# A change to a kernel

A Trainium2 kernel in Tile for eight cores. Each change is traced through the code before it is run; then its result is given, and at the end why.

## The inputs

From the reference program:

~~~python
kernel_name = 'mk_conv_preact_d2_conv_nhwc768_a0687b'
~~~

The reference program's inputs, by name, type and shape, before any split over the cores:

~~~text
x: bfloat16 [2, 48, 48, 768]
L0_conv_qkv_w: bfloat16 [768, 2304]
L0_conv_qkv_b: bfloat16 [2304]
L0_conv_proj_w: bfloat16 [768, 768]
L0_conv_proj_b: bfloat16 [768]
L0_conv_rel_pos_h: bfloat16 [95, 64]
L0_conv_rel_pos_w: bfloat16 [95, 64]
L1_conv_w1: bfloat16 [2, 8, 96, 96]
L1_conv_b1: bfloat16 [2, 8, 96]
L1_conv_w2: bfloat16 [2, 8, 96, 96]
L1_conv_b2: bfloat16 [2, 8, 96]
~~~

## The kernel

This version passes the check below.

~~~python
import numpy as np
import ml_dtypes
from concourse import mybir
import concourse.bass as bass
from concourse.libnrt import PhysicalAddress, get_dma_mask_from_physical, logical_to_physical_core_id
from concourse.kernels.custom_comms.operand import DstId, remote_transfer
ACT = mybir.ActivationFunctionType
ALU = mybir.AluOpType
AX = mybir.AxisListType
BF = mybir.dt.bfloat16
F32 = mybir.dt.float32
NB = ml_dtypes.bfloat16
NARM = 512
def input_shard_spec():
    return {"x": ("core_a", None, None, None)}
def _consts():
    c = {}
    c["ident"] = np.eye(128, dtype=np.float32).astype(NB)
    t = np.arange(2304)
    oh = np.zeros((64, 2304), np.float32)
    oh[(t // 48) % 16, t] = 1
    oh[16 + t % 48, t] = 1
    c["onehot"] = oh.astype(NB)
    g = np.zeros((128, 6, 32), np.float32)
    gt = np.zeros((32, 6, 128), np.float32)
    for cb in range(6):
        for p in range(128):
            gr = (cb * 128 + p) // 24
            g[p, cb, gr] = 1.0 / (24 * 2304)
            gt[gr, cb, p] = 1.0
    c["gmap"] = g
    c["gmapt"] = gt.astype(NB)
    a = np.zeros((96, 96), np.float32)
    for i in range(96):
        a[i, (i // 24) * 24:(i // 24) * 24 + 24] = 1.0 / (24 * 2304)
    m4 = np.zeros((96, 4), np.float32)
    for i in range(96):
        m4[i, i // 24] = 1.0 / (24 * 2304)
    c["gsel"] = m4
    n = 48
    s = 1.0 / np.sqrt(n)
    w = np.arange(n)
    kw = np.arange(25)
    th = 2 * np.pi * np.outer(w, kw) / n
    f1 = np.zeros((2, 48, 25, 2, 2))
    for h in range(2):
        f1[h, :, :, h, 0] = np.cos(th) * s
        f1[h, :, :, h, 1] = -np.sin(th) * s
    c["f1"] = f1.reshape(96, 100).astype(NB)
    th = 2 * np.pi * np.outer(w, w) / n
    co, si = np.cos(th) * s, np.sin(th) * s
    f2 = np.zeros((48, 2, 2, 48))
    f2[:, 0, 0, :] = co
    f2[:, 1, 0, :] = si
    f2[:, 0, 1, :] = -si
    f2[:, 1, 1, :] = co
    c["f2"] = f2.reshape(96, 96).astype(NB)
    ga = np.zeros((2, 48, 48, 2, 2))
    gb = np.zeros((2, 48, 48, 2, 2))
    for k in range(2):
        ga[k, :, :, k, 0] = co
        ga[k, :, :, k, 1] = si
        gb[k, :, :, k, 0] = -si
        gb[k, :, :, k, 1] = co
    c["ga"] = ga.reshape(96, 192).astype(NB)
    c["gb"] = gb.reshape(96, 192).astype(NB)
    th = 2 * np.pi * np.outer(kw, w) / n
    wt = np.full((25, 1), 2.0)
    wt[0] = wt[24] = 1.0
    im = -np.sin(th) * s * wt
    im[0] = 0
    im[24] = 0
    g1 = np.zeros((2, 25, 2, 2, 48))
    for h in range(2):
        g1[h, :, 0, h, :] = np.cos(th) * s * wt
        g1[h, :, 1, h, :] = im
    c["g1"] = g1.reshape(100, 96).astype(NB)
    sel = np.zeros((128, 64), np.float32)
    sel[:, 16:] = 1
    c["sel"] = sel.astype(NB)
    return c
LIMIT = 70.0
def kernel(tc, ins, outs):
    nc = tc.nc
    x = ins["x"]
    out = outs[0]
    xb = x.rearrange("b h w c -> (b h w) c")
    cst = {k: nc.inline_tensor(np.ascontiguousarray(v), name="k_" + k) for k, v in _consts().items()}
    qkv_w, qkv_b = ins["L0_conv_qkv_w"], ins["L0_conv_qkv_b"]
    proj_w, proj_b = ins["L0_conv_proj_w"], ins["L0_conv_proj_b"]
    w1, b1, w2, b2 = (ins["L1_conv_" + k] for k in ("w1", "b1", "w2", "b2"))
    ag = nc.dram_tensor("ag_buf", [2, 2304, 768], BF)
    rs_ = nc.sync.partition_id() % 4
    rv_ = nc.vector.partition_id() % 4
    pid0 = nc.sync.partition_id()
    mmul = nc.tensor.matmul
    def mm(o, lhsT, rhs, start=True, stop=True):
        mmul(o, lhsT=lhsT, rhs=rhs, start=start, stop=stop, skip_group_check=True)
    opener = {}
    def acc(tile_, o, lhsT, rhs, first, stop):
        key = id(tile_)
        opens = key not in opener
        m = mmul(o, lhsT=lhsT, rhs=rhs, start=opens, stop=stop, skip_group_check=True)
        if opens:
            opener[key] = (tile_, m)
        elif first:
            tc.add_manual_dep(m.ins, opener[key][1].ins.name, mybir.DependencyInfo(mybir.DependencyClass.NoSync, mybir.DependencyReason.DATA), reason="bank cleared first")
    from contextlib import ExitStack
    with ExitStack() as top:
        pa = top.enter_context(tc.sbuf_pool(name="pa", bufs=1))
        OA = [pa.tile([128, 4, 768], BF, name=f"OA{q}") for q in range(3)]
        OC = [pa.tile([128, 2, 768], BF, name=f"OC{q}") for q in range(3)]
        stg = pa.tile([128, 4, 12], F32, name="stg")
        cc = top.enter_context(tc.collective(replica_groups=[list(range(8))], shared_outs=[t[:] for t in OA + OC] + [stg[:], ag[:]], sems=13))
        def group_send(parts):
            for arm in tc.SwitchCoreId([mybir.EngineType.Pool], n=NARM):
                rank = arm.logical % 8
                base = arm.logical - rank
                g, r = rank // 4, rank % 4
                dst = [logical_to_physical_core_id(base + 4 * g + i, arm.node_id_4, trn_type="TRN2") for i in range(4)]
                ids = []
                mask = 0xffff
                for d in dst:
                    p = PhysicalAddress.from_phys(d)
                    ids.append(DstId(rid=p.rid, pnc=p.pnc))
                    mask &= get_dma_mask_from_physical(arm.pa.phys, d)
                for sem, src, to in parts:
                    cc.remote_dma_fused([remote_transfer(dst_ids=ids, dma_engine_mask=mask, remote_sem=cc.sems[sem].sem, src=src, dsts=[to(r)] * 4)])
        def cload(key, shape, dt, eng=nc.gpsimd):
            tl = pa.tile(shape, dt, name="c_" + key)
            eng.dma_start(out=tl[:], in_=cst[key][:])
            return tl
        pb = ExitStack()
        pbp = pb.enter_context(tc.sbuf_pool(name="pb", bufs=1))
        xT = pbp.tile([128, 6, 2304], BF, name="xT")
        Wr = pbp.tile([128, 6, 3, 192], BF, name="Wr")
        Wqk = pbp.tile([128, 6, 3, 2, 64], BF, name="Wqk")
        Wv = pbp.tile([128, 6, 192], BF, name="Wv")
        ident = cload("ident", [128, 128], BF, nc.scalar)
        pload = ExitStack()
        plp = pload.enter_context(tc.sbuf_pool(name="plp", bufs=1))
        xq = plp.tile([96, 24, 768], BF, name="xq")
        def xload(k):
            ds = []
            for i in range(3):
                ds.append(nc.sync.dma_start(out=xq[:, 6 * k + 2 * i:6 * k + 2 * i + 2, :], in_=xb[bass.ds((rs_ + k) % 4 * 576 + 192 * i, 192), :].rearrange("(t p) c -> p t c", p=96)))
            return ds[0]
        xload(0)
        gmap = cload("gmap", [128, 6, 32], F32, nc.scalar)
        gmapt = cload("gmapt", [32, 6, 128], BF, nc.scalar)
        xload(1)
        xload(2)
        sy = nc.sync
        qa = [[pbp.tile([128, 2304], BF, name=f"qa{h}{g}") for g in range(3)] for h in range(3)]
        ka = [pbp.tile([128, 2304], BF, name=f"ka{h}") for h in range(3)]
        V = pbp.tile([128, 18, 3, 65], BF, name="V")
        nc.gpsimd.memset(V[:, :, :, 64:65], 1.0)
        ph1 = ExitStack()
        psA = ph1.enter_context(tc.psum_pool(name="psA", bufs=5))
        psN = ph1.enter_context(tc.psum_pool(name="psN", bufs=1))
        s1p = psN.tile([128, 512], F32, name="sm")
        ones = pa.tile([128, 1], BF, name="ones")
        nc.vector.memset(ones[:], 1.0)
        warm = pa.tile([128, 1], BF, name="warm")
        nc.scalar.activation(warm[:], ones[:], ACT.Exp)
        st = pa.tile([128, 12], F32, name="st")
        wide0 = plp.tile([128, 512], BF, name="wide0")
        nc.vector.memset(wide0[:], 0.0)
        def keep0(n):
            scr = psA.tile([128, 512], F32, name="mmp")
            for _ in range(n):
                mm(scr[:], wide0[:, 0:128], wide0[:])
        keep0(9)
        def quarter(k):
            for i in range(3):
                for c3 in range(2):
                    ptf = psA.tile([128, 1024], BF, name="mmp")
                    pt = ptf[:, 0:576].rearrange("p (c t) -> p c t", c=3)
                    for c in range(3):
                        cb = 3 * c3 + c
                        for t2 in range(2):
                            nc.tensor.transpose(pt[:, c, 96 * t2:96 * t2 + 96], xq[:, 6 * k + 2 * i + t2, 128 * cb:128 * cb + 128], ident[0:96, 0:96])
                    nc.vector.tensor_copy(xT[:, 3 * c3:3 * c3 + 3, bass.ds((rv_ + k) % 4 * 576 + 192 * i, 192)], pt)
                yield i
        first = tc.manual_schedule(engines={mybir.EngineType.PE})
        first.__enter__()
        for i in quarter(0):
            sqx = plp.tile([96, 2, 768], BF, name="sqx", bufs=2)
            nc.scalar.activation(sqx[:, 0, :], xq[:, 2 * i, :], ACT.Square)
            if i < 2:
                nc.scalar.activation(sqx[:, 1, :], xq[:, 2 * i + 1, :], ACT.Square)
            else:
                nc.vector.tensor_tensor(out=sqx[:, 1, :], in0=xq[:, 5, :], in1=xq[:, 5, :], op=ALU.mult)
            for k, src in enumerate((xq[:, 2 * i:2 * i + 2, :], sqx)):
                for t2 in range(2):
                    t = 2 * i + t2
                    for cb in range(6):
                        acc(s1p, s1p[:, 6 * k + cb:6 * k + cb + 1], src[:, t2, 128 * cb:128 * cb + 128], ones[0:96, :], first=(t == 0), stop=(t == 5))
                if not k:
                    keep0(2)
        stc = nc.vector.tensor_copy(st[:], s1p[:, 0:12])
        group_send([(6, st[:], lambda r: stg[:, r, :])])
        first_x = xload(3)
        tc.add_manual_dep(first_x.ins, stc.ins.name, mybir.DependencyInfo(mybir.DependencyClass.Sync, mybir.DependencyReason.DATA), reason="statistics leave first")
        with tc.issue_after(first_x.ins):
            for cb0 in (0, 3):
                for j in range(2):
                    nc.sync.dma_start(out=Wr[:, cb0:cb0 + 3, j, :], in_=qkv_w[128 * cb0:128 * cb0 + 384, bass.ds(rs_ * 192 + 768 * j, 192)].rearrange("(cb p) m -> p cb m", p=128))
            qb_col = pa.tile([64, 3], BF, name="qb_col")
            vb_ab = pa.tile([128, 1], BF, name="vb_ab")
            vb_c = pa.tile([64, 1], BF, name="vb_c")
            sy.dma_start(out=qb_col[:], in_=qkv_b[bass.ds(rs_ * 192, 192)].rearrange("(h d) -> d h", d=64))
            sy.dma_start(out=vb_ab[:], in_=qkv_b[bass.ds(rs_ * 192 + 1536, 128)].rearrange("(d o) -> d o", o=1))
            sy.dma_start(out=vb_c[:], in_=qkv_b[bass.ds(rs_ * 192 + 1664, 64)].rearrange("(d o) -> d o", o=1))
            rpn = pa.tile([95, 2, 64], BF, name="rpn")
            sy.dma_start(out=rpn[:, 0, :], in_=ins["L0_conv_rel_pos_h"][:, :])
            sy.dma_start(out=rpn[:, 1, :], in_=ins["L0_conv_rel_pos_w"][:, :])
        for _ in quarter(1):
            keep0(1)
        cc.wait_inc(cc.sems[6], 16 * 4, acquire=[stg[:]])
        st2 = pa.tile([128, 12], F32, name="st2")
        nc.vector.tensor_reduce(st2[:], stg[:].rearrange("p r k -> p k r"), axis=AX.X, op=ALU.add)
        sm = psN.tile([128, 512], F32, name="sm")
        gs = sm[0:32, 0:2]
        for cb in range(6):
            mm(gs, gmap[:, cb, :], st2[:].rearrange("p (k c) -> p c k", c=6)[:, cb, :], start=(cb == 0), stop=(cb == 5))
        for k in (2, 3):
            for _ in quarter(k):
                keep0(1)
        gsb = pa.tile([32, 2], F32, name="gsb")
        gv = pa.tile([32, 2], F32, name="gv")
        hneg = pa.tile([128, 1], F32, name="hneg")
        nc.vector.memset(hneg[:], -0.5)
        nc.vector.tensor_copy(gsb[:], gs)
        def rstd(dst, mean, ex2, tmp, eps):
            p = mean.shape[0]
            nc.vector.tensor_tensor(out=tmp, in0=mean, in1=mean, op=ALU.mult)
            nc.vector.tensor_tensor(out=tmp, in0=ex2, in1=tmp, op=ALU.subtract)
            nc.vector.tensor_scalar(tmp, tmp, 0.0, eps, op0=ALU.max, op1=ALU.add)
            nc.gpsimd.tensor_tensor(out=dst, in0=tmp, in1=hneg[0:p, :], op=ALU.pow)
        gtmp = pa.tile([32, 1], F32, name="gtmp")
        rstd(gv[:, 0:1], gsb[:, 0:1], gsb[:, 1:2], gtmp[:], 1e-5)
        nc.vector.tensor_tensor(out=gv[:, 1:2], in0=gsb[:, 0:1], in1=gv[:, 0:1], op=ALU.mult)
        gvh = pa.tile([32, 3], BF, name="gvh")
        nc.vector.tensor_copy(gvh[:, 0:2], gv[:])
        nc.vector.tensor_tensor(out=gvh[:, 2:3], in0=gv[:, 0:1], in1=gvh[:, 0:1], op=ALU.subtract)
        rp = sm[:, 16:34].rearrange("p (c k) -> p c k", k=3)
        for cb in range(6):
            mm(rp[:, cb, :], gmapt[:, cb, :], gvh[:])
        rch = pa.tile([128, 6, 1], F32, name="rch")
        rpc = pa.tile([128, 6, 3], F32, name="rpc")
        mr = pa.tile([128, 6, 1], BF, name="mr")
        nc.vector.tensor_copy(rpc[:], rp)
        nc.vector.tensor_tensor(out=rch[:], in0=rpc[:, :, 0:1], in1=rpc[:, :, 2:3], op=ALU.add)
        nc.vector.tensor_copy(mr[:], rpc[:, :, 1:2])
        for cb in range(6):
            src = Wr[:, cb, 0:2, :].rearrange("p j (h d) -> p h j d", d=64)
            if cb % 2:
                nc.scalar.activation(Wqk[:, cb], src, ACT.Copy, scale=rch[:, cb, :])
            else:
                nc.vector.tensor_scalar(Wqk[:, cb], src, rch[:, cb, :], None, op0=ALU.mult)
        bp = sm[:, 40:48]
        for h in range(3):
            for cb in range(6):
                mm(bp[0:64, h:h + 1], Wr[:, cb, 0, 64 * h:64 * h + 64], mr[:, cb, :], start=(cb == 0), stop=(cb == 5))
        keep0(4)
        qbias = pa.tile([128, 3], F32, name="qbias")
        nc.vector.memset(qbias[64:128, :], 0.0)
        cvab = pa.tile([128, 1], F32, name="cvab")
        cvc = pa.tile([64, 1], F32, name="cvc")
        nc.vector.tensor_tensor(out=qbias[0:64, :], in0=qb_col[:], in1=bp[0:64, 0:3], op=ALU.subtract)
        Rp = pa.tile([64, 2, 160], BF, name="Rp")
        nc.vector.memset(Rp[:], 0.0)
        rtpf = psA.tile([128, 1024], BF, name="mmp")
        rtp = rtpf[0:64, 0:192].rearrange("p (k j) -> p k j", k=2)
        for k in range(2):
            nc.tensor.transpose(rtp[:, k, 0:95], rpn[:, k, :], ident[0:95, 0:95])
            nc.vector.tensor_copy(Rp[:, k, 16:111], rtp[:, k, 0:95][:, ::-1])
        first.__exit__(None, None, None)
        pload.close()
        pr = pb.enter_context(tc.sbuf_pool(name="pr", bufs=1))
        rhS = [pr.tile([48, 2304], BF, name="rhS", bufs=2) for h in range(3)]
        half = pa.tile([128, 2], BF, name="half")
        nc.vector.memset(half[:], 0.0)
        nc.vector.memset(half[0:64, 0:1], 1.0)
        nc.vector.memset(half[64:128, 1:2], 1.0 / 64)
        nrm = pa.tile([128, 3, 2], F32, name="nrm")
        npsf = psN.tile([128, 512], F32, name="nps")
        nps = npsf[:, 0:108].rearrange("p (h t k) -> p h t k", h=3, k=2)
        copies = []
        late = []
        def qkproj(h):
            for n in range(6):
                p = psA.tile([128, 512], F32, name="mmp")
                for cb in range(6):
                    mm(p[:, 0:384], Wqk[:, cb, h, :, :].rearrange("p a d -> p (a d)"), xT[:, cb, 384 * n:384 * n + 384], start=(cb == 0), stop=(cb == 5))
                sl = slice(384 * n, 384 * n + 384)
                nc.vector.tensor_scalar(qa[h][0][0:64, sl], p[0:64, 0:384], qbias[0:64, h:h + 1], None, op0=ALU.add)
                nc.scalar.activation(ka[h][0:64, sl], p[64:128, 0:384], ACT.Copy, scale=0.125)
                sq = pr.tile([128, 384], BF, name="sq", bufs=5)
                nc.scalar.activation(sq[:], p[:, 0:384], ACT.Square, bias=qbias[:, h:h + 1])
                late.append((h, n, sq))
                if len(late) > 3:
                    norms(*late.pop(0))
                yield
            for g in (1, 2):
                copies.append(nc.sync.dma_start(out=qa[h][g][0:64, :], in_=qa[h][0][0:64, :]))
        def norms(h, n, sq):
            for t in range(3):
                mm(nps[:, h, 3 * n + t, :], sq[:, 128 * t:128 * t + 128], half[:])
            if n == 5:
                nc.vector.tensor_reduce(nrm[:, h, :], nps[:, h].rearrange("p t k -> p k t"), axis=AX.X, op=ALU.max)
        def rel(h):
            q3 = qa[h][0][0:64, :].rearrange("p (h w) -> p h w", w=48)
            for b in range(5):
                lo, hi = 10 * b, min(48, 10 * b + 10)
                p = psA.tile([128, 512], F32, name="mmp")
                for i, w_ in enumerate(range(lo, hi)):
                    mm(p[64:128, 48 * i:48 * i + 48], Rp[:, 1, 47 - w_:111 - w_], q3[:, :, w_])
                nw = hi - lo
                nc.vector.tensor_copy(
                    qa[h][0][64:128, :].rearrange("p (h w) -> p w h", w=48)[:, lo:hi, :],
                    p[64:128, 0:48 * nw].rearrange("p (w h) -> p w h", h=48))
                yield
            for b in range(5):
                lo, hi = 10 * b, min(48, 10 * b + 10)
                p = psA.tile([128, 512], F32, name="mmp")
                for i, h_ in enumerate(range(lo, hi)):
                    st0 = 16 + 47 - h_
                    mm(p[0:48, 48 * i:48 * i + 48], Rp[:, 0, st0:st0 + 48], q3[:, h_, :])
                nc.scalar.activation(rhS[h][:, 48 * lo:48 * hi], p[0:48, 0:48 * (hi - lo)], ACT.Copy)
                yield
            nc.sync.dma_start(out=qa[h][0][64:80, :], in_=rhS[h][0:16, :])
            for g in (1, 2):
                nc.sync.dma_start(out=qa[h][g][64:80, :], in_=rhS[h][16 * g:16 * g + 16, :])
                nc.sync.dma_start(out=qa[h][g][80:128, :], in_=qa[h][0][80:128, :])
        def vproj():
            for t in range(0, 18, 2):
                p = psA.tile([128, 512], F32, name="mmp")
                for i in range(2):
                    for cb in range(6):
                        mm(p[:, 192 * i:192 * i + 192], xT[:, cb, 128 * (t + i):128 * (t + i) + 128], Wv[:, cb, :], start=(cb == 0), stop=(cb == 5))
                nc.vector.tensor_copy(V[:, t:t + 2, :, 0:64], p[:, 0:384].rearrange("p (t h d) -> p t h d", t=2, d=64))
                yield
        def weave(main, fill, ratio):
            acc_ = 0.0
            for _ in main:
                acc_ += ratio
                while acc_ >= 1:
                    acc_ -= 1
                    next(fill, None)
            for _ in fill:
                pass
        sqR = pa.tile([64, 2, 160], BF, name="sqR")
        nc.vector.tensor_tensor(out=sqR[:], in0=Rp[:], in1=Rp[:], op=ALU.mult)
        gps = psN.tile([128, 512], F32, name="sm")[0:1, :]
        mm(gps[:, 0:320], ones[0:64, :], sqR[:].rearrange("p k j -> p (k j)"))
        g4 = pa.tile([1, 4], F32, name="g4")
        nc.vector.tensor_reduce(g4[:, 2:4], gps[:, 0:320].rearrange("p (k j) -> p k j", k=2), axis=AX.X, op=ALU.max)
        order = tc.manual_schedule(engines={mybir.EngineType.PE})
        order.__enter__()
        for _ in qkproj(0):
            pass
        weave(qkproj(1), rel(0), 1.8)
        with tc.issue_after(copies[0].ins):
            nc.sync.dma_start(out=Wr[:, :, 2, :], in_=qkv_w[:, bass.ds(rs_ * 192 + 1536, 192)].rearrange("(cb p) m -> p cb m", p=128))
            for h in range(3):
                sy.dma_start(out=ka[h][64:128, :], in_=cst["onehot"][:])
            sel = cload("sel", [128, 64], BF, sy)
            f1 = cload("f1", [96, 100], BF, sy)
            f2 = cload("f2", [96, 96], BF, sy)
            ga = cload("ga", [96, 192], BF, sy)
            gb = cload("gb", [96, 192], BF, sy)
            g1 = cload("g1", [100, 96], BF, sy)
            gsel = cload("gsel", [96, 4], F32, sy)
            pw = pa.tile([128, 6, 2, 96], BF, name="pw")
            pbias = pa.tile([96, 2, 96], BF, name="pbias")
            xr = pa.tile([96, 24, 2, 96], BF, name="xr")
            x2 = pa.tile([96, 24, 2, 96], BF, name="x2")
            for blk in range(2):
                cs = bass.ds(rs_ * 96 + 384 * blk, 96)
                for r in range(4):
                    nc.sync.dma_start(out=pw[:, r, blk, :], in_=proj_w[192 * r:192 * r + 128, cs])
                    p0 = 64 * (r % 2)
                    nc.sync.dma_start(out=pw[p0:p0 + 64, 4 + r // 2, blk, :], in_=proj_w[192 * r + 128:192 * r + 192, cs])
                nc.sync.dma_start(out=pbias[:, blk, :], in_=proj_b[cs].rearrange("(o m) -> o m", o=1).broadcast_to([96, 96]))
                nc.sync.dma_start(out=xr[:, :, blk, :], in_=xb[:, cs].rearrange("(j p) c -> p j c", p=96))
            w1s = pa.tile([96, 2, 2, 96], BF, name="w1s")
            w2s = pa.tile([96, 2, 2, 96], BF, name="w2s")
            b1s = pa.tile([96, 2, 2], BF, name="b1s")
            R2a = pa.tile([97, 2, 2, 96], BF, name="R2a")
            R2b = pa.tile([96, 2, 2, 96], BF, name="R2b")
            for blk in range(2):
                bs = bass.ds(rs_ + 4 * blk, 1)
                nc.sync.dma_start(out=w1s[:, blk, :, :], in_=w1[:, bs, :, :].rearrange("k n i o -> i (n k) o"))
                nc.sync.dma_start(out=w2s[:, blk, :, :], in_=w2[:, bs, :, :].rearrange("k n i o -> i (n k) o"))
                nc.sync.dma_start(out=b1s[:, blk, :], in_=b1[:, bs, :].rearrange("k n i -> i (n k)"))
                nc.sync.dma_start(out=R2a[96:97, blk, :, :], in_=b2[:, bs, :].rearrange("k n o -> n k o"))
        nc.gpsimd.tensor_copy(R2a[0:96], w2s[:])
        nc.gpsimd.tensor_scalar(R2b[:, :, 0, :], w2s[:, :, 1, :], -1.0, None, op0=ALU.mult)
        nc.gpsimd.tensor_copy(R2b[:, :, 1, :], w2s[:, :, 0, :])
        b1f = pa.tile([96, 2, 2], F32, name="b1f")
        nc.gpsimd.tensor_copy(b1f[:], b1s[:])
        xrb = xr
        for j in range(24):
            nc.gpsimd.tensor_tensor(out=xrb[:, j], in0=xr[:, j], in1=pbias[:], op=ALU.add)
        weave(qkproj(2), rel(1), 1.8)
        for cb in range(6):
            nc.gpsimd.tensor_scalar(Wv[:, cb, :], Wr[:, cb, 2, :], rch[:, cb, :], None, op0=ALU.mult)
        sm2 = psN.tile([128, 512], F32, name="sm")
        bp = sm2[:, 32:40]
        for cb in range(6):
            mm(bp[:, 3:4], Wr[:, cb, 2, 0:128], mr[:, cb, :], start=(cb == 0), stop=(cb == 5))
        for cb in range(6):
            mm(bp[0:64, 4:5], Wr[:, cb, 2, 128:192], mr[:, cb, :], start=(cb == 0), stop=(cb == 5))
        nc.vector.tensor_tensor(out=cvab[:], in0=vb_ab[:], in1=bp[:, 3:4], op=ALU.subtract)
        nc.vector.tensor_tensor(out=cvc[:], in0=vb_c[:], in1=bp[0:64, 4:5], op=ALU.subtract)
        vp = vproj()
        next(vp)
        next(vp)
        for item in late:
            norms(*item)
        next(vp)
        n2 = pa.tile([128, 2], F32, name="n2")
        nc.vector.tensor_reduce(n2[:], nrm[:].rearrange("p h k -> p k h"), axis=AX.X, op=ALU.max)
        idf = pa.tile([128, 128], F32, name="idf")
        nc.gpsimd.tensor_copy(idf[:], ident[:])
        gpt = psN.tile([128, 512], F32, name="sm")[0:1, :]
        for k in range(2):
            mm(gpt[:, 128 * k:128 * k + 128], n2[:, k:k + 1], idf[:])
        nc.vector.tensor_reduce(g4[:, 0:2], gpt[:, 0:256].rearrange("p (k j) -> p k j", k=2), axis=AX.X, op=ALU.max)
        hp = pa.tile([1, 4], F32, name="hp")
        nc.vector.memset(hp[:], 0.5)
        g4r = pa.tile([1, 4], F32, name="g4r")
        nc.gpsimd.tensor_tensor(out=g4r[:], in0=g4[:], in1=hp[:], op=ALU.pow)
        gsum = pa.tile([1, 2], F32, name="gsum")
        nc.vector.tensor_reduce(gsum[:, 0:1], g4r[:, 1:4], axis=AX.X, op=ALU.add)
        nc.vector.tensor_tensor(out=gsum[:, 1:2], in0=gsum[:, 0:1], in1=g4r[:, 0:1], op=ALU.mult)
        okf = pa.tile([1, 1], mybir.dt.int32, name="okf")
        nc.vector.tensor_scalar(okf[:], gsum[:, 1:2], LIMIT, None, op0=ALU.is_le)
        weave(vp, rel(2), 1.8)
        order.__exit__(None, None, None)
        safe = nc.values_load(okf[0:1, 0:1], engines=[mybir.EngineType.PE, mybir.EngineType.DVE], min_val=0, max_val=1)
        fb = [psA.tile([128, 512], F32, name="mmp") for _ in range(2)]
        m6 = pr.tile([128, 6], F32, name="m6")
        mx = pr.tile([128, 1], F32, name="mx")
        dg = pr.tile([128, 128], BF, name="dg")
        mms, dvs = tc.alloc_semaphore("fb_pe"), tc.alloc_semaphore("fb_dve")
        with tc.If(safe == 0):
            with tc.tile_critical(name="row_max", sync_engine=mybir.EngineType.DVE):
                with nc.Fori(0, 18, engines={mybir.EngineType.PE, mybir.EngineType.DVE}) as it:
                    qs = bass.ds(it * 128, 128)
                    nm, nd = 0, 0
                    free = [0, 0]
                    need = 0
                    def product(bank, o, lhsT, rhs):
                        nonlocal nm
                        nc.tensor.wait_ge(dvs, it * 33 + max(free[bank], need))
                        mmul(o, lhsT=lhsT, rhs=rhs, start=True, stop=True, skip_group_check=True).then_inc(mms, 1)
                        nm += 1
                        nc.vector.wait_ge(mms, it * 21 + nm)
                    for h in range(3):
                        for i in range(6):
                            g, a0, n = i // 2, 512 * (i % 2), (512, 256)[i % 2]
                            product(i % 2, fb[i % 2][:, 0:n], qa[h][g][:, qs], ka[h][:, 768 * g + a0:768 * g + a0 + n])
                            nc.vector.tensor_reduce(m6[:, i:i + 1], fb[i % 2][:, 0:n], axis=AX.X, op=ALU.max).then_inc(dvs, 1)
                            nd += 1
                            free[i % 2] = nd
                        nc.vector.wait_ge(dvs, it * 33 + nd)
                        nc.vector.tensor_reduce(mx[:], m6[:], axis=AX.X, op=ALU.max).then_inc(dvs, 1)
                        nd += 1
                        nc.vector.wait_ge(dvs, it * 33 + nd)
                        nc.vector.tensor_scalar(dg[:], ident[:], mx[:], -1.0, op0=ALU.mult, op1=ALU.mult).then_inc(dvs, 1)
                        nd += 1
                        need = nd
                        product(0, fb[0][64:128, 0:128], sel[:], dg[:])
                        for g in range(3):
                            nc.vector.tensor_tensor(out=qa[h][g][64:128, qs], in0=fb[0][64:128, 0:128], in1=qa[h][g][64:128, qs], op=ALU.add).then_inc(dvs, 1)
                            nd += 1
                        free[0] = nd
                    assert (nm, nd) == (21, 33)
        ph1.close()
        pq = pb.enter_context(tc.sbuf_pool(name="pq", bufs=1))
        patt = ExitStack()
        psS = patt.enter_context(tc.psum_pool(name="psS", bufs=2))
        psO = patt.enter_context(tc.psum_pool(name="psO", bufs=2))
        psM = patt.enter_context(tc.psum_pool(name="psM", bufs=2))
        On = {}
        chunks = [(qb, h, kt, c) for qb in range(3) for h in range(3) for kt in range(18) for c in range(3)]
        steps = [chunks[i:i + 4] for i in range(0, len(chunks), 4)]
        Ps = {}
        Os = {}
        def score(i):
            cs = steps[i]
            S = psS.tile([128, 1024], F32, name="S")
            pos = 0
            while pos < len(cs):
                qb, h, kt, c = cs[pos]
                n = 1
                if pos % 2 == 0 and pos + 1 < len(cs) and cs[pos + 1] == (qb, h, kt, c + 1):
                    n = 2
                q0 = 768 * qb + 256 * c
                mm(S[:, 256 * pos:256 * (pos + n)], ka[h][:, 128 * kt:128 * kt + 128], qa[h][kt // 6][:, q0:q0 + 256 * n])
                pos += n
            P = pq.tile([128, 1024], BF, name="P", bufs=4)
            nn = 256 * len(cs)
            nc.scalar.activation(P[:, 0:nn], S[:, 0:nn], ACT.Exp)
            Ps[i] = P
        def weigh(i):
            P = Ps.pop(i)
            for pos, (qb, h, kt, c) in enumerate(steps[i]):
                if (qb, h) not in Os:
                    Os[qb, h] = psO.tile([128, 6, 65], F32, name="O")
                O = Os[qb, h]
                for s in range(2):
                    a = 256 * pos + 128 * s
                    acc(O, O[:, 2 * c + s, :], P[:, a:a + 128], V[:, kt, h, :], first=(kt == 0), stop=(kt == 17))
                if kt == 17 and c == 2:
                    normalise(qb, h, O)
        def normalise(qb, h, O):
            if (qb, h // 2) not in On:
                On[qb, h // 2] = pq.tile([128, 6, 128 if h < 2 else 64], BF, name="On" if h < 2 else "Oc", bufs=2)
            rc = pq.tile([128, 6, 1], F32, name="rc", bufs=2)
            nc.vector.reciprocal(rc[:], O[:, :, 64:65])
            nc.vector.tensor_tensor(out=On[qb, h // 2][:, :, 64 * (h % 2):64 * (h % 2) + 64], in0=O[:, :, 0:64], in1=rc[:].broadcast_to([128, 6, 64]), op=ALU.mult)
        def exchange(qb, part, pool=None):
            np_ = 64 if part else 128
            pab = (pool or psM).tile([128, 1024], BF, name="mmp")
            for t in range(6):
                nc.tensor.transpose(pab[0:np_, 128 * t:128 * t + 128], On[qb, part][:, t, :], ident[:])
                if t % 2:
                    yield
            o = pq.tile([np_, 768], BF, name=f"o{part}", bufs=2)
            nc.vector.tensor_scalar(o[:], pab[0:np_, 0:768], (cvc if part else cvab)[:], None, op0=ALU.add)
            if part:
                group_send([(3 + qb, o[:], lambda r: OC[qb][64 * (r % 2):64 * (r % 2) + 64, r // 2, :])])
                cc.wait_inc(cc.sems[3 + qb], 16 * 4, acquire=[OC[qb][:]])
            else:
                group_send([(qb, o[:], lambda r: OA[qb][:, r, :])])
                cc.wait_inc(cc.sems[qb], 16 * 4, acquire=[OA[qb][:]])
        def projmm(qb, p, jj, j, kts):
            for kt in kts:
                src = OA[qb][:, kt, 96 * j:96 * j + 96] if kt < 4 else OC[qb][:, kt - 4, 96 * j:96 * j + 96]
                yield mm(p[0:96, 192 * jj:192 * jj + 192], src, pw[:, kt, :, :], start=(kt == 0 and jj == 0), stop=(kt == 5))
        def projout(qb, p, j0):
            nc.vector.tensor_tensor(out=x2[:, 8 * qb + j0:8 * qb + j0 + 2].rearrange("p j b c -> p (j b c)"), in0=p[0:96, 0:384], in1=xrb[:, 8 * qb + j0:8 * qb + j0 + 2].rearrange("p j b c -> p (j b c)"), op=ALU.add)
        def proj(qb, pool):
            for j0 in range(0, 8, 2):
                p = pool.tile([128, 512], F32, name="mmp")
                for jj in range(2):
                    yield from projmm(qb, p, jj, j0 + jj, range(6))
                projout(qb, p, j0)
                rowsums(qb, j0)
            if qb == 1:
                nc.gpsimd.tensor_copy(shl[:, 0], s01[:])
                nc.gpsimd.tensor_tensor(out=shl[:, 1], in0=s01[:], in1=shl[:, 0], op=ALU.subtract)
        def rowsums(qb, j0):
            xv = x2[:, 8 * qb + j0:8 * qb + j0 + 2].rearrange("p j b c -> p j (b c)")
            sq2 = pq.tile([96, 2, 192], F32, name="sq2", bufs=2)
            nc.gpsimd.tensor_tensor(out=sq2[:], in0=xv, in1=xv, op=ALU.mult)
            for k, v in ((0, xv), (1, sq2)):
                if qb == 0 and j0 == 0:
                    nc.gpsimd.tensor_tensor(out=s01[:, k], in0=v[:, 0], in1=v[:, 1], op=ALU.add)
                    continue
                for j in range(2):
                    nc.gpsimd.tensor_tensor(out=s01[:, k], in0=v[:, j], in1=s01[:, k], op=ALU.add)
        s01 = pa.tile([96, 2, 192], F32, name="s01")
        shl = pa.tile([96, 2, 2, 192], BF, name="shl")
        side = []
        credit = 0
        n = len(steps)
        with tc.manual_schedule(engines={mybir.EngineType.PE}):
            for i in range(n + 2):
                if i < n:
                    score(i)
                if i >= 2:
                    k = i - 2
                    weigh(k)
                    for qb, h, kt, c in steps[k]:
                        if (kt, c) == (17, 2):
                            if h == 1:
                                side.insert(0, (k + 2, exchange(qb, 0), True))
                            elif h == 2 and qb < 2:
                                side.insert(0, (k + 2, exchange(qb, 1), True))
                                side.append((k + 4, proj(qb, psM), False))
                    ready = [it for it in side if it[0] <= k]
                    credit = 2 if ready and ready[0][2] else min(credit, 0.99) + 1.6
                    while credit >= 1:
                        credit -= 1
                        ready = [it for it in side if it[0] <= k]
                        if ready and next(ready[0][1], 0) == 0:
                            side.remove(ready[0])
            for _, gen, _ in side:
                for _ in gen:
                    pass
        patt.close()
        psL = top.enter_context(tc.psum_pool(name="psL", bufs=8, reuse_waits="tile"))
        ps = []
        with tc.manual_schedule(engines={mybir.EngineType.PE}):
            for j0 in range(0, 8, 2):
                if j0 == 4:
                    for _ in exchange(2, 1, psL):
                        pass
                p = psL.tile([128, 512], F32, name="mmp")
                ps.append(p)
                for jj in range(2):
                    for _ in projmm(2, p, jj, j0 + jj, range(4)):
                        pass
                mm(p[0:96, 0:384], ident[0:96, 0:96], xrb[:, 16 + j0:18 + j0].rearrange("p j b c -> p (j b c)"), start=False, stop=False)
        pb.close()
        pl = top.enter_context(tc.sbuf_pool(name="pl", bufs=1, reuse_waits="tile"))
        lam = 0.01
        warm2 = pl.tile([128, 1], BF, name="warm2")
        nc.scalar.activation(warm2[:], ones[:], ACT.Gelu)
        U = [pl.tile([96, 25, 24, 4], BF, name=f"U{b}") for b in range(2)]
        Z = [pl.tile([96, 25, 96], BF, name=f"Z{b}") for b in range(2)]
        X = [pl.tile([96, 2, 25, 48], BF, name=f"X{b}") for b in range(2)]
        o1 = [pl.tile([97, 2, 25, 48], BF, name=f"o1{b}") for b in range(2)]
        Y = [pl.tile([96, 13, 2, 96], BF, name=f"Y{b}") for b in range(2)]
        T = [pl.tile([96, 48, 50], BF, name=f"T{b}") for b in range(2)]
        T2 = [pl.tile([100, 24, 96], BF, name=f"T2{b}") for b in range(2)]
        FO = [pl.tile([96, 24, 96], BF, name=f"FO{b}") for b in range(2)]
        for b in range(2):
            nc.gpsimd.memset(o1[b][96:97, 0], 1.0)
        turn = [0]
        def evac(out, in_):
            turn[0] ^= 1
            if turn[0]:
                nc.vector.tensor_copy(out, in_)
            else:
                nc.scalar.activation(out, in_, ACT.Copy)
        def fftw(b, j0, nj):
            p = psL.tile([128, 512], F32, name="mmp")
            for jj in range(nj):
                mm(p[0:96, 100 * jj:100 * jj + 100], x2[:, j0 + jj, b, :], f1[:])
            evac(U[b][:, :, j0:j0 + nj, :].rearrange("p k j f -> p j k f"), p[0:96, 0:100 * nj].rearrange("p (j k f) -> p j k f", k=25, f=4))
        kws = ((0, 6), (6, 12), (12, 18), (18, 25))
        dc = [pl.tile([96, 1], F32, name=f"dc{b}") for b in range(2)]
        def to_h(b, c):
            k0, k1 = kws[c]
            n = k1 - k0
            p = psL.tile([128, 1024], BF, name="mmp")
            for kk in range(n):
                nc.tensor.transpose(p[0:96, 96 * kk:96 * kk + 96], U[b][:, k0 + kk].rearrange("p j f -> p (j f)"), ident[0:96, 0:96])
            nc.vector.tensor_copy(Z[b][:, k0:k1, :], p[0:96, 0:96 * n].rearrange("p (k c) -> p k c", c=96))
        def ffth(b, c):
            k0, k1 = kws[c]
            for a0 in range(k0, k1, 4):
                n = min(4, k1 - a0)
                p = psL.tile([128, 512], F32, name="mmp")
                for kk in range(n):
                    mm(p[0:96, 96 * kk:96 * kk + 96], Z[b][:, a0 + kk, :], f2[:])
                if a0 == 0:
                    nc.vector.tensor_copy(dc[b][:], p[0:96, 0:1])
                evac(X[b][:, :, a0:a0 + n, :].rearrange("p r k h -> p k r h"), p[0:96, 0:96 * n].rearrange("p (k r h) -> p k r h", k=n, r=2))
                if a0 == 0:
                    nc.vector.tensor_tensor(out=X[b][:, 0, 0, 0:1], in0=dc[b][:], in1=m48[:, b:b + 1], op=ALU.subtract)
        def mlp1(b, c):
            k0, k1 = kws[c]
            a, n = 48 * k0, 48 * (k1 - k0)
            Xf = X[b][:].rearrange("p r k h -> p r (k h)")
            of = o1[b][0:96].rearrange("p r k h -> p r (k h)")
            for ro in range(2):
                p = psL.tile([128, 512], F32, name="mmp")
                wa, wb = ((0, 2), (1, 0))[ro]
                mm(p[0:96, 0:n], w1n[:, b, wa, :], Xf[:, 0, a:a + n], start=True, stop=False)
                mm(p[0:96, 0:n], w1n[:, b, wb, :], Xf[:, 1, a:a + n], start=False, stop=True)
                nc.scalar.activation(of[:, ro, a:a + n], p[0:96, 0:n], ACT.Gelu, bias=b1f[:, b, ro:ro + 1])
        def pairs(c):
            kp = list(range(kws[c][0] // 2, (kws[c][1] + 1) // 2))
            return [kp[i:i + 2] for i in range(0, len(kp), 2)]
        def mlp2(b, c):
            o1v = o1[b][:].rearrange("p r k h -> p r (k h)")
            for grp in pairs(c):
                p = psL.tile([128, 512], F32, name="mmp")
                for i, kp in enumerate(grp):
                    fs = slice(96 * kp, min(1200, 96 * kp + 96))
                    m = fs.stop - fs.start
                    mm(p[0:m, 192 * i:192 * i + 192], o1v[0:97, 0, fs], R2a[:, b], start=True, stop=False)
                    mm(p[0:m, 192 * i:192 * i + 192], o1v[0:96, 1, fs], R2b[:, b], start=False, stop=True)
                spans = [(96, 0, len(grp))] if grp[-1] != 12 else [(96, 0, len(grp) - 1), (48, len(grp) - 1, len(grp))]
                for m, i0, i1 in spans:
                    if i1 == i0:
                        continue
                    pv = p[0:m, 192 * i0:192 * i1]
                    yb = pl.tile([96, 384], BF, name="yb", bufs=3)
                    cl = pl.tile([96, 384], BF, name="cl", bufs=3)
                    n = 192 * (i1 - i0)
                    nc.scalar.activation(yb[0:m, 0:n], pv, ACT.Copy)
                    nc.vector.tensor_scalar(cl[0:m, 0:n], yb[0:m, 0:n], lam, -lam, op0=ALU.min, op1=ALU.max)
                    nc.vector.tensor_tensor(out=Y[b][0:m, grp[0] + i0:grp[0] + i1].rearrange("p k r c -> p (k r c)"), in0=yb[0:m, 0:n], in1=cl[0:m, 0:n], op=ALU.subtract)
        def ifth(b, c):
            gav = ga[:].rearrange("p (h f) -> p h f", f=4)
            gbv = gb[:].rearrange("p (h f) -> p h f", f=4)
            for grp in pairs(c):
                full = [kp for kp in grp if kp < 12]
                p = psL.tile([128, 512], F32, name="mmp")
                for i, kp in enumerate(full):
                    mm(p[0:96, 192 * i:192 * i + 192], Y[b][:, kp, 0, :], ga[:], start=True, stop=False)
                    mm(p[0:96, 192 * i:192 * i + 192], Y[b][:, kp, 1, :], gb[:], start=False, stop=True)
                if full:
                    nf = len(full)
                    evac(T[b][:, :, 4 * full[0]:4 * full[0] + 4 * nf].rearrange("p h (k f) -> p k h f", f=4), p[0:96, 0:192 * nf].rearrange("p (k h f) -> p k h f", k=nf, f=4))
                if grp[-1] == 12:
                    q = p[0:96, 192:288]
                    mm(q, Y[b][0:48, 12, 0, :], gav[0:48, :, 0:2], start=True, stop=False)
                    mm(q, Y[b][0:48, 12, 1, :], gbv[0:48, :, 0:2], start=False, stop=True)
                    nc.vector.tensor_copy(T[b][:, :, 48:50], q.rearrange("p (h f) -> p h f", f=2))
        def to_kw(b, j0):
            p = psL.tile([128, 1024], BF, name="mmp")
            Tv = T[b][:].rearrange("p (j h) k -> p j (h k)", h=2)
            for jj in range(8):
                nc.tensor.transpose(p[0:100, 96 * jj:96 * jj + 96], Tv[:, j0 + jj, :], ident[0:96, 0:96])
            evac(T2[b][:, j0:j0 + 8, :], p[0:100, 0:768].rearrange("p (j c) -> p j c", c=96))
        def iftw(b, j0):
            for a0 in (j0, j0 + 4):
                p = psL.tile([128, 512], F32, name="mmp")
                if a0 > j0:
                    mm(p[0:96, 0:384], ident[0:96, 0:96], x2[:, a0:a0 + 4, b, :], start=True, stop=False)
                    mm(p[0:96, 0:384], g1[:], T2[b][:, a0:a0 + 4, :], start=False, stop=True)
                    nc.scalar.activation(FO[b][:, a0:a0 + 4, :], p[0:96, 0:384].rearrange("p (j c) -> p j c", c=96), ACT.Copy)
                    continue
                mm(p[0:96, 0:384], g1[:], T2[b][:, a0:a0 + 4, :])
                nc.vector.tensor_tensor(out=FO[b][:, a0:a0 + 4, :], in0=p[0:96, 0:384].rearrange("p (j c) -> p j c", c=96), in1=x2[:, a0:a0 + 4, b, :], op=ALU.add)
        ob = out.rearrange("b h w c -> b (h w) c")
        sent = []
        def deliver(new):
            old = sent[-1] if sent else None
            if new is not None:
                sent.append(new)
            for arm in tc.SwitchCoreId([mybir.EngineType.Pool], n=NARM):
                rank = arm.logical % 8
                base = arm.logical - rank
                b, r = rank // 4, rank % 4
                d = logical_to_physical_core_id(base, arm.node_id_4, trn_type="TRN2")
                p = PhysicalAddress.from_phys(d)
                mask = get_dma_mask_from_physical(arm.pa.phys, d)
                if new is not None:
                    blk, j0 = new
                    c0 = 96 * r + 384 * blk
                    dst = ag[b, 96 * j0:96 * j0 + 768, c0:c0 + 96].rearrange("(j p) c -> p j c", p=96)
                    cc.remote_dma_fused([remote_transfer(dst_ids=[DstId(rid=p.rid, pnc=p.pnc)], dma_engine_mask=mask, remote_sem=cc.sems[7 + 3 * blk + j0 // 8].sem, src=FO[blk][:, j0:j0 + 8, :], dsts=[dst])])
                if rank == 0 and old is not None:
                    blk, j0 = old
                    n = sum(bin(get_dma_mask_from_physical(logical_to_physical_core_id(base + i, arm.node_id_4, trn_type="TRN2"), d)).count("1") for i in range(8))
                    cc.wait_inc(cc.sems[7 + 3 * blk + j0 // 8], n, acquire=[ag[:, 96 * j0:96 * j0 + 768, 384 * blk:384 * blk + 384]])
            if old is not None:
                blk, j0 = old
                with tc.If(pid0 == 0):
                    for b in range(2):
                        sl = (b, slice(96 * j0, 96 * j0 + 768), slice(384 * blk, 384 * blk + 384))
                        nc.sync.dma_start(out=ob[sl].rearrange("(p t) c -> p t c", p=128), in_=ag[sl].rearrange("(p t) c -> p t c", p=128))
        sumsf = psL.tile([128, 512], F32, name="mmp")
        sums = sumsf[0:96, 0:384]
        onesq = pl.tile([96, 96], BF, name="onesq")
        nc.gpsimd.memset(onesq[:], 1.0)
        wide = pl.tile([128, 512], BF, name="wide")
        nc.gpsimd.memset(wide[:], 0.0)
        w1n = pl.tile([96, 2, 3, 96], BF, name="w1n")
        m48 = pl.tile([96, 2], F32, name="m48")
        def close_stats():
            gs8 = pl.tile([96, 4, 4], F32, name="gs8")
            nc.vector.tensor_reduce(gs8[:].rearrange("p a g -> p (a g)"), sums.rearrange("p (a c) -> p a c", c=24), axis=AX.X, op=ALU.add)
            nc.vector.tensor_tensor(out=gs8[:], in0=gs8[:], in1=gsel[:].rearrange("p (o g) -> p o g", o=1).broadcast_to([96, 4, 4]), op=ALU.mult)
            gm = pl.tile([96, 2, 2], F32, name="gm")
            nc.vector.tensor_reduce(gm[:].rearrange("p a b -> p b a"), gs8[:].rearrange("p (k b) g -> p k b g", k=2), axis=AX.X, op=ALU.add)
            r2 = pl.tile([96, 2], F32, name="r2")
            t2 = pl.tile([96, 2], F32, name="t2")
            hneg2 = pl.tile([96, 2], F32, name="hneg2")
            nc.gpsimd.memset(hneg2[:], -0.5)
            nc.vector.tensor_tensor(out=t2[:], in0=gm[:, :, 0], in1=gm[:, :, 0], op=ALU.mult)
            nc.vector.tensor_tensor(out=t2[:], in0=gm[:, :, 1], in1=t2[:], op=ALU.subtract)
            nc.vector.tensor_scalar(t2[:], t2[:], 0.0, 1e-5, op0=ALU.max, op1=ALU.add)
            nc.gpsimd.tensor_tensor(out=r2[:], in0=t2[:], in1=hneg2[:], op=ALU.pow)
            nc.vector.tensor_scalar(m48[:], gm[:, :, 0], 48.0, None, op0=ALU.mult)
            for b in range(2):
                nc.vector.tensor_scalar(w1n[:, b, 0:2, :], w1s[:, b], r2[:, b:b + 1], None, op0=ALU.mult)
                nc.vector.tensor_scalar(w1n[:, b, 2, :], w1s[:, b, 1, :], r2[:, b:b + 1], -1.0, op0=ALU.mult, op1=ALU.mult)
        with tc.manual_schedule(engines={mybir.EngineType.PE}):
            def keep(n):
                scr = psL.tile([128, 512], F32, name="mmp")
                for _ in range(n):
                    mm(scr[:], ident[:], wide[:])
            for q in range(2):
                mm(sums, onesq[:], shl[:, q].rearrange("p k c -> p (k c)"), start=(q == 0), stop=False)
            for j0 in (0, 4, 8, 12):
                fftw(0, j0, 4)
            keep(7)
            x2q = pl.tile([96, 8, 2, 96], BF, name="x2q")
            for i, p in enumerate(ps):
                for jj in range(2):
                    for _ in projmm(2, p, jj, 2 * i + jj, range(4, 6)):
                        pass
                evac(x2[:, 16 + 2 * i:18 + 2 * i].rearrange("p j b c -> p (j b c)"), p[0:96, 0:384])
                nc.scalar.activation(x2q[:, 2 * i:2 * i + 2], x2[:, 16 + 2 * i:18 + 2 * i], ACT.Square)
            for j0 in (16, 20):
                fftw(0, j0, 4)
            for k in range(2):
                for j in range(8):
                    src = x2q[:, j] if k else x2[:, 16 + j]
                    mm(sums[:, 192 * k:192 * k + 192], onesq[:], src.rearrange("p b c -> p (b c)"), start=False, stop=(j == 7))
                if not k:
                    fftw(1, 0, 4)
                    to_h(0, 0)
            close_stats()
            stages = (to_h, ffth, mlp1, mlp2, ifth)
            def step(b, t):
                for lag in (4, 3, 2, 1, 0):
                    if 0 <= t - lag < 4:
                        stages[lag](b, t - lag)
            to_h(0, 1)
            ffth(0, 0)
            to_h(0, 2)
            ffth(0, 1)
            to_h(0, 3)
            fftw(1, 4, 4)
            ffth(0, 2)
            fftw(1, 8, 4)
            ffth(0, 3)
            fftw(1, 12, 4)
            fftw(1, 16, 4)
            mlp1(0, 0)
            mlp1(0, 1)
            fftw(1, 20, 4)
            mlp2(0, 0)
            mlp1(0, 2)
            mlp2(0, 1)
            ifth(0, 0)
            mlp1(0, 3)
            mlp2(0, 2)
            ifth(0, 1)
            mlp2(0, 3)
            ifth(0, 2)
            to_h(1, 0)
            ifth(0, 3)
            to_h(1, 1)
            ffth(1, 0)
            keep(3)
            to_kw(0, 0)
            to_kw(0, 8)
            to_h(1, 2)
            iftw(0, 0)
            deliver((0, 0))
            to_kw(0, 16)
            ffth(1, 1)
            iftw(0, 8)
            deliver((0, 8))
            to_h(1, 3)
            iftw(0, 16)
            deliver((0, 16))
            mlp1(1, 0)
            ffth(1, 2)
            mlp1(1, 1)
            ffth(1, 3)
            mlp2(1, 0)
            mlp1(1, 2)
            ifth(1, 0)
            mlp2(1, 1)
            mlp1(1, 3)
            ifth(1, 1)
            mlp2(1, 2)
            keep(1)
            mlp2(1, 3)
            ifth(1, 2)
            keep(2)
            ifth(1, 3)
            keep(3)
            to_kw(1, 0)
            to_kw(1, 8)
            iftw(1, 0)
            deliver((1, 0))
            to_kw(1, 16)
            iftw(1, 8)
            deliver((1, 8))
            iftw(1, 16)
            deliver((1, 16))
            deliver(None)
~~~

## The check

Each version is built for the chip and then run in the instruction-level simulator with its race detector on. The run must end, and the outputs must be finite and agree with the reference within bounds. A version can fail by a data race, a semaphore race, a deadlock, NaN or inf, wrong values, a read of memory that it has not written, or a refusal by the build. The simulator fills memory that was never written with NaN and refuses most reads of bytes that still belong to an earlier tile. Tile gives a tile its slot at its first write; tiles of one tag take their slots in the order in which the code first writes them, while other ready work may be reordered; a deadlock over slots is found when the kernel is built.

## Change 1, to the kernel above

~~~diff
--- before.py
+++ after.py
@@ -483,16 +483,17 @@
         pq = pb.enter_context(tc.sbuf_pool(name="pq", bufs=1))
         patt = ExitStack()
         psS = patt.enter_context(tc.psum_pool(name="psS", bufs=2))
-        psO = patt.enter_context(tc.psum_pool(name="psO", bufs=2))
-        psM = patt.enter_context(tc.psum_pool(name="psM", bufs=2))
+        psO = patt.enter_context(tc.psum_pool(name="psO", bufs=1))
+        psM = patt.enter_context(tc.psum_pool(name="psM", bufs=1))
         On = {}
         chunks = [(qb, h, kt, c) for qb in range(3) for h in range(3) for kt in range(18) for c in range(3)]
-        steps = [chunks[i:i + 4] for i in range(0, len(chunks), 4)]
+        cuts = [0, 2] + list(range(6, len(chunks) - 5, 6)) + [len(chunks) - 2, len(chunks)]
+        steps = [chunks[a:b] for a, b in zip(cuts, cuts[1:])]
         Ps = {}
         Os = {}
         def score(i):
             cs = steps[i]
-            S = psS.tile([128, 1024], F32, name="S")
+            S = psS.tile([128, 1536], F32, name="S")
             pos = 0
             while pos < len(cs):
                 qb, h, kt, c = cs[pos]
@@ -502,7 +503,7 @@
                 q0 = 768 * qb + 256 * c
                 mm(S[:, 256 * pos:256 * (pos + n)], ka[h][:, 128 * kt:128 * kt + 128], qa[h][kt // 6][:, q0:q0 + 256 * n])
                 pos += n
-            P = pq.tile([128, 1024], BF, name="P", bufs=4)
+            P = pq.tile([128, 1536], BF, name="P", bufs=4)
             nn = 256 * len(cs)
             nc.scalar.activation(P[:, 0:nn], S[:, 0:nn], ACT.Exp)
             Ps[i] = P
@@ -551,6 +552,7 @@
                     yield from projmm(qb, p, jj, j0 + jj, range(6))
                 projout(qb, p, j0)
                 rowsums(qb, j0)
+                yield "pause"
             if qb == 1:
                 nc.gpsimd.tensor_copy(shl[:, 0], s01[:])
                 nc.gpsimd.tensor_tensor(out=shl[:, 1], in0=s01[:], in1=shl[:, 0], op=ALU.subtract)
@@ -568,28 +570,40 @@
         shl = pa.tile([96, 2, 2, 192], BF, name="shl")
         side = []
         credit = 0
+        half_done = None
         n = len(steps)
+        def between(k):
+            nonlocal credit, half_done
+            ready = [it for it in side if it[0] <= k]
+            credit = 2 if ready and ready[0][2] else min(credit, 0.99) + 2.3
+            while credit >= 1:
+                credit -= 1
+                ready = [it for it in side if it[0] <= k]
+                if ready:
+                    it = next((it for it in ready if it is half_done), ready[0])
+                    got = next(it[1], 0)
+                    half_done = it
+                    if got == 0:
+                        side.remove(it)
+                        half_done = None
+                    elif got == "pause":
+                        credit = min(credit, 0.99)
+                        half_done = None
         with tc.manual_schedule(engines={mybir.EngineType.PE}):
             for i in range(n + 2):
                 if i < n:
                     score(i)
                 if i >= 2:
                     k = i - 2
+                    between(k)
                     weigh(k)
                     for qb, h, kt, c in steps[k]:
                         if (kt, c) == (17, 2):
                             if h == 1:
-                                side.insert(0, (k + 2, exchange(qb, 0), True))
+                                side.insert(0, (k + 1, exchange(qb, 0), True))
                             elif h == 2 and qb < 2:
-                                side.insert(0, (k + 2, exchange(qb, 1), True))
+                                side.insert(0, (k + 1, exchange(qb, 1), True))
                                 side.append((k + 4, proj(qb, psM), False))
-                    ready = [it for it in side if it[0] <= k]
-                    credit = 2 if ready and ready[0][2] else min(credit, 0.99) + 1.6
-                    while credit >= 1:
-                        credit -= 1
-                        ready = [it for it in side if it[0] <= k]
-                        if ready and next(ready[0][1], 0) == 0:
-                            side.remove(ready[0])
             for _, gen, _ in side:
                 for _ in gen:
                     pass
~~~

### Trace

1. Hunks in order.
   - `psO` and `psM` go from two buffers to one.
   - `steps` is cut by `cuts`, with six chunks in most steps.
   - `S` grows to `[128, 1536]` F32.
   - `P` grows to `[128, 1536]` BF with four buffers.
   - `proj` yields `"pause"` after each pair of row blocks.
   - `between(k)` replaces the inline side loop. It runs before `weigh(k)`, with rate 2.3 and a `half_done` item.
   - Exchanges become ready at `k + 1` instead of `k + 2`.

2. PSUM space. `S` takes 1536*4 = 6144 B, exactly three banks, and two buffers take six. `O` is 6*65*4 = 1560 B, one bank. Tag `mmp` is 2048 B for both the bf16 1024 and the F32 512 form, one bank. The total is 6+1+1 = 8 banks, and eight exist. `psA` and `psN` are closed by `ph1.close()`, and `psL` opens after `patt.close()`. It fits exactly.

3. SBUF space, since `P` grows by 4*1024 = 4096 B.
   - `pa`: OA 18432, OC 9216, xr and x2 18432, pw 2304, s01 and shl 3072. With the constants, weights and 32-byte padded small tiles it comes to 62272.
   - `pb`: xT 27648, Wr 6912, Wqk 4608, Wv 2304, qa 41472, ka 13824, V 7040, together 103808.
   - `pr`: rhS 9216, sq 3840, m6, mx and dg 320, together 13376.
   - `pq`: P 12288, On 3072, Oc 1536, rc 64, o0 and o1 6144, sq2 3072, together 26176.
   - The sum is 205632. The Trainium skill's SBUF page gives about 208 KiB usable. There are about 7,200 B left.

4. Do the cuts cover every chunk once? There are 3*3*18*3 = 486 chunks. `range(6, 481, 6)` gives 6..480, then 484 and 486 follow. Sizes are 2, 4, 79 times 6, 4, 2, which sum to 486 in 83 steps. A head has 54 chunks, a multiple of 6, so no step holds chunks of two heads.

5. Does a score matmul cross a bank? Each position is 256 fp32 columns, half a bank. `n = 2` is taken only at even `pos`, so it fills one bank.
   - Step 0: c=0,1 as one pair.
   - Step 1 (chunks 2..5): c=2 at pos 0, c=0 at pos 1, pair c=1,2 at pos 2.
   - A middle step: pair at 0, single at 2, single at 3, pair at 4.
   - The last step: c=1,2 as a pair.

   Positions 2 and 3 share a bank, and each matmul starts its own group. The second clears only bits, and nothing accumulates on the first, so its data stay.

6. Is the exp legal on 1536 columns? It reads three banks from one tile. The Trainium skill's ScalarE page allows 4K free elements from PSUM, and its errata page says one instruction may read several banks. `P[:, 0:nn]` writes as much as `weigh` reads: the largest `a + 128` is 1536.

7. Slots of `S` and `P`. `score(i)` needs exp(i-2) to have read its slot. That exp needs `weigh(i-6)` to have released its P slot, and PE issues `weigh(i-6)` at iteration i-4. No cycle exists.

8. One `O` bank: can the next head write before the division has read the old one? Head (0,0) ends in chunk 53, step 9, where `normalise` is written. Head (0,1) first writes in `weigh(10)`, a new tile that takes its slot after the old one is released. The tile's semaphores make PE wait for the reciprocal and the multiply on DVE. `normalise` needs only O's matmuls, an `On` slot and an `rc` slot. `On[2,0]` needs exchange(0,0), done at k=20. `opener` keeps each tile object alive, so an id is not reused, and each O opens with its own `start=True`. The other column groups of the bank are held behind the opener by the manual dependency.

9. One `mmp` bank: can an exchange start while a projection tile is half filled? PE would then wait for a slot whose remaining matmuls stand behind it, a deadlock. A projection group takes 12 matmul yields and a thirteenth `next` that runs `projout`, `rowsums` and pauses. `mm` returns None, so those yields equal neither 0 nor `"pause"`, and `half_done` stays set. Run by hand:
   - exchange(0,0) is ready at k=19 and takes four `next` calls in k=19,20.
   - exchange(0,1) runs at 28,29. proj(0) starts at 31, with pauses at 36 and 42.
   - exchange(1,0) is ready at 46 in mid-group. `half_done` keeps proj(0) to its pause at 48, and the exchange runs at 49,50.
   - exchange(1,1) is ready at 55 with group four half full. The pause falls at 56 and the exchange runs at 57,58.
   - proj(0) ends and proj(1) begins at 59, with pauses at 65, 71 and 77.
   - exchange(2,0), ready at 73, runs at 78,79. Group four of proj(1) takes six calls by k=82.

10. The drain after the loop ignores `half_done`. Would an exchange stand in front of a half-filled projection there? At k=82 `side` holds only proj(1), because exchange(2,0) left at 79. The drain finishes group four and writes `shl`. exchange(2,1) is not put in `side` (`qb < 2`) and uses `psL` later. That closes it.

11. Reuse of the `mmp` slot between finished users: `pab` is last read by the DVE add into `o`, and `p` by `projout`. Both readers are written before the next tile's first write, and neither depends on later PE work.

12. Earlier readiness and the move before `weigh(k)`: an exchange inserted after `weigh(k)` starts at the earliest in `between(k+1)`. `normalise` is already traced, so the transposes carry a dependency on the `On` columns. For part 0, h=0 and h=1 are both written. For part 1, `Oc` is 64 wide and filled by h=2.

13. Collective side: each semaphore of the exchanges is still used once, with target 64. exchange(0,1) ends at k=29 before proj(0) at 31, and exchange(1,1) at 58 before proj(1) at 59, so `OA` and `OC` acquires precede their readers. All cores run the same order, and each sends its part before its PE reaches the projection that needs the peers' parts.

14. `s01` is set by qb=0, j0=0 and then accumulated in the same order. `shl` is written in the drain, before the statistics matmuls read it. `nonlocal` names variables of `kernel` that are bound before `between` is defined.

15. Weighing: no fault was met. The riskiest access is the single `mmp` bank shared by exchange and projection. It is closed by `next((it for it in ready if it is half_done), ready[0])` together with the pause, and by the drain holding one item only. The remaining doubt is scheduling on Pool and the full PSUM. The forecast is a pass.

Verdict before the run: it passes the check (chance of passing: 86 in 100).

### Result

The version passed the check.

## Why change 1 passed

A near version deadlocked:

~~~text
concourse.bass_interp.DeadlockException: Deadlock detected!
Tile mmp_4220 (needed by I-4221, InstMatmult from kernel.py::531) is waiting for a slot of tag 'mmp' (without tag= or offset=, a tile's tag is its name) of pool 'psM' (bufs=1); all of that tag's slots are held by mmp_4152.
If the tiles on a line above must be live at the same time, raise bufs= for their tag or give some of them another tag.
Core 0, ins I-4222, InstMatmult from kernel.py::531 deadlocked waiting for instruction I-4221, InstMatmult from kernel.py::531 to start in instruction I-4222
[cut]
~~~

From that version to this one:

~~~diff
--- before.py
+++ after.py
@@ -571,7 +571,8 @@
         side = []
         credit = 0
+        half_done = None
         n = len(steps)
         def between(k):
-            nonlocal credit
+            nonlocal credit, half_done
             ready = [it for it in side if it[0] <= k]
             credit = 2 if ready and ready[0][2] else min(credit, 0.99) + 2.3
@@ -580,9 +581,13 @@
                 ready = [it for it in side if it[0] <= k]
                 if ready:
-                    got = next(ready[0][1], 0)
+                    it = next((it for it in ready if it is half_done), ready[0])
+                    got = next(it[1], 0)
+                    half_done = it
                     if got == 0:
-                        side.remove(ready[0])
+                        side.remove(it)
+                        half_done = None
                     elif got == "pause":
                         credit = min(credit, 0.99)
+                        half_done = None
         with tc.manual_schedule(engines={mybir.EngineType.PE}):
             for i in range(n + 2):
~~~

`psM` now has one `mmp` bank. `proj` holds it from its first matmul to the add in `projout`, and `exchange` takes the same tag for `pab`. PE follows the written order under `manual_schedule`. An exchange written into a half-filled group would thus wait for a slot whose release needs matmuls behind it. The settled Tile rule and the message give this.

Exchange(1,0) becomes ready at k=46, after 7 of the 12 matmuls of `proj(0)`'s third group. It sits first in `side`. The line `it = next((it for it in ready if it is half_done), ready[0])` keeps drawing from the projection until `yield "pause"` clears `half_done` at k=48. The exchange then takes k=49 and k=50, and finishes before another group opens.

The near version drew from `ready[0]`. Its message says `mmp_4220` waits for the only slot, held by `mmp_4152`. Counted from the hunk headers, line 531 is the `nc.tensor.transpose(pab[...` line of `exchange`, so `mmp_4220` is the exchange's `pab`. The message does not name the holder's line. The first exchange to meet an open group is exchange(1,0) at k=46, and a finished tile would have freed its slot, so `mmp_4152` is the open projection tile. The original kernel also drew from `ready[0]`, but `bufs=2` gave the exchange a second bank.

The drain needs no guard: `side` then holds only `proj(1)`. PSUM is 6+1+1 = 8 banks, and `P`'s growth leaves about 7,200 B of SBUF.

The trace in hindsight. Step 9 decided it, with step 10 for the drain. Recounted from the credits, its pauses 36, 42, 48, 56, 65, 71 and 77 hold, as do the exchange trips 49–50, 57–58 and 78–79 and the six calls of the last group taken by k=82. The 83 steps, the 486 chunks, the 205632 B and the eight banks hold too. The result settles the doubt left in step 15: the schedule on Pool and a PSUM with no spare bank build and run in the simulator. It settles nothing about a chip; that is not run. No step rested on left-out lines.

To carry over. When a PSUM tag shared by interleaved generators drops to one buffer under a manual PE order, check by running the credit loop that no second generator writes its tile between the first's opening matmul and the written read that frees it, the final drain included.
